# A change to a kernel

A Trainium2 kernel in Tile for eight cores. Each change is traced through the code before it is run; then its result is given, and at the end why.

## The inputs

From the reference program:

~~~python
kernel_name = 'mk_xattn_seq_d1_seqx_r4_04629a'
~~~

The reference program's inputs, by name, type and shape, before any split over the cores:

~~~text
x: bfloat16 [4, 1024, 256]
ctx_1024: bfloat16 [4, 77, 256]
L0_xattn_sa_ln_g: bfloat16 [256]
L0_xattn_sa_ln_b: bfloat16 [256]
L0_xattn_sa_in_w: bfloat16 [768, 256]
L0_xattn_sa_in_b: bfloat16 [768]
L0_xattn_sa_out_w: bfloat16 [256, 256]
L0_xattn_sa_out_b: bfloat16 [256]
L0_xattn_ca_q_ln_g: bfloat16 [256]
L0_xattn_ca_q_ln_b: bfloat16 [256]
L0_xattn_ca_kv_ln_g: bfloat16 [256]
L0_xattn_ca_kv_ln_b: bfloat16 [256]
L0_xattn_ca_in_w: bfloat16 [768, 256]
L0_xattn_ca_in_b: bfloat16 [768]
L0_xattn_ca_out_w: bfloat16 [256, 256]
L0_xattn_ca_out_b: bfloat16 [256]
L0_xattn_moe_ln_g: bfloat16 [256]
L0_xattn_moe_ln_b: bfloat16 [256]
L0_xattn_router_w: bfloat16 [8, 256]
L0_xattn_router_b: bfloat16 [8]
L0_xattn_e_fc1_w: bfloat16 [8, 1024, 256]
L0_xattn_e_fc1_b: bfloat16 [8, 1024]
L0_xattn_e_fc2_w: bfloat16 [8, 256, 1024]
L0_xattn_e_fc2_b: bfloat16 [8, 256]
~~~

## The kernel

This version passes the check below.

~~~python
import concourse.bass as bass
import concourse.tile as tile
from concourse import mybir
from concourse.masks import make_identity
BF = mybir.dt.bfloat16
F32 = mybir.dt.float32
U32 = mybir.dt.uint32
ACT = mybir.ActivationFunctionType
ALU = mybir.AluOpType
AX = mybir.AxisListType
P = 128
D = 256
S = 1024
OWN = 512
H = 16
NE = 8
FF = 1024
KC = 77
PRE = "L0_xattn_"
def input_shard_spec():
    b = ("core_a", "core_b")
    return {"x": (b, None, None), "ctx_1024": (b, None, None)}
def kernel(tc, ins, outs):
    nc = tc.nc
    w = {k[len(PRE):]: v for k, v in ins.items() if k.startswith(PRE)}
    with (
        tc.sbuf_pool(name="const", bufs=1) as cp,
        tc.sbuf_pool(name="work", bufs=2) as wp,
        tc.psum_pool(name="psum", bufs=1) as pp,
    ):
        Kernel(nc, tc, ins, w, outs[0], cp, wp, pp).run()
class SaUnit:
    def __init__(self, k, t, hq, kc):
        self.k, self.t, self.hq, self.kc = k, t, hq, kc
    def scores(self):
        k, kc = self.k, self.kc
        self.sc = k.big()
        for b in range(2):
            k.nc.tensor.matmul(self.sc[:, b, :].rearrange("p (h q) -> p h q", h=4), k.kT[:, self.hq, kc * P:(kc + 1) * P],
                               k.qM[:, self.hq, 4 * b:4 * b + 4, self.t * P:(self.t + 1) * P], start=True, stop=True)
    def exp(self):
        self.ex = self.k.wp.tile([P, 2, 512], BF, name="ex", tag="ex", bufs=4)
        self.k.nc.scalar.activation(self.ex[:], self.sc[:], ACT.Exp, scale=0.25)
    def av(self):
        k, kc, hq = self.k, self.kc, self.hq
        e = self.ex[:].rearrange("p a b -> p (a b)")
        if kc == 0:
            k.sa_acc = k.acc((P, 8, 32))
            k.nc.tensor.matmul(k.sa_acc[:].rearrange("p a b -> p (a b)"), k.zero[0:1, 0:P], k.zero[0:1, 0:256], start=True, stop=False)
        for h in range(8):
            k.nc.tensor.matmul(k.sa_acc[:, h, 0:17], e[:, h * P:(h + 1) * P], k.V[:, kc, hq * 8 + h, :], start=False, stop=kc == 7 and h == 7)
        if kc == 7:
            k.normalize(0, self.t, hq, k.sa_acc, k.a_tok)
            if hq == 1:
                k.side.append(k.chain(self.t))
class CaUnit:
    def __init__(self, k, t, hq, q2T):
        self.k, self.t, self.hq, self.q2T, self.done = k, t, hq, q2T, False
    def scores(self):
        k = self.k
        self.sc = k.big()
        f = self.sc[:].rearrange("p a b -> p (a b)")
        for h in range(8):
            k.nc.tensor.matmul(f[:KC, h * P:(h + 1) * P], k.k2M[:, self.hq, h, :], self.q2T[:, self.hq, :], start=True, stop=True)
    def exp(self):
        self.ex = self.k.wp.tile([P, 2, 512], BF, name="ex", tag="ex", bufs=4)
        self.k.nc.scalar.activation(self.ex[:KC], self.sc[:KC], ACT.Exp, scale=0.25)
    def av(self):
        k = self.k
        acc = k.misc((P, 8, 32))
        e = self.ex[:].rearrange("p a b -> p (a b)")
        for h in range(8):
            k.nc.tensor.matmul(acc[:, h, 0:17], e[:KC, h * P:(h + 1) * P], k.V2[:KC, self.hq * 8 + h, :], start=True, stop=True)
        k.normalize(1, self.t, self.hq, acc, k.a2_tok)
        self.done = True
class Kernel:
    def __init__(self, nc, tc, ins, w, out, cp, wp, pp):
        self.nc, self.tc, self.ins, self.w, self.out = nc, tc, ins, w, out
        self.cp, self.wp, self.pp = cp, wp, pp
        self.halves = pp.tile([P, 2, 256], F32, name="halves")
        self.turn = 0
    def big(self, shape=(P, 2, 512), dt=F32):
        return self.pp.tile(list(shape), dt, name="big", tag="big", bufs=3)
    def acc(self, shape=(P, 512), dt=F32):
        return self.pp.tile(list(shape), dt, name="acc", tag="acc", bufs=1)
    def misc(self, shape=(P, 256), dt=F32):
        self.turn = 1 - self.turn
        a = self.halves[:, self.turn, :]
        n = 1
        for d in shape[1:]:
            n *= d
        if dt != F32:
            a = a.bitcast(dt)
        a = a[0:shape[0], 0:n]
        if len(shape) == 3:
            a = a.rearrange("p (a b) -> p a b", a=shape[1])
        return a
    def const(self, shape, dt, name):
        return self.cp.tile(list(shape), dt, name=name)
    def run(self):
        self.load()
        E = mybir.EngineType
        with self.tc.manual_schedule(engines={E.PE, E.Activation, E.DVE, E.Pool}):
            self.start()
            self.attention()
            self.moe()
            self.gather()
    def load(self):
        nc, w = self.nc, self.w
        const = self.const
        x, ctx = self.ins["x"], self.ins["ctx_1024"]
        self.xs = const([P, 8, D], BF, "xs")
        self.vecE = const([3, D], BF, "vecE")
        self.vecL = const([7, D], BF, "vecL")
        self.wT = {nm: const([P, 2, 3 * D], BF, f"{nm}_wT") for nm in ("sa", "ca")}
        self.woT = {nm: const([P, 2, D], BF, f"{nm}_woT") for nm in ("sa", "ca")}
        self.bc = {}
        for nm in ("sa", "ca"):
            self.bc[nm, "v"] = const([P, D], BF, f"{nm}_vb")
            self.bc[nm, "o"] = const([P, D], BF, f"{nm}_ob")
        self.rb = const([P, NE], BF, "rb")
        self.rw = const([NE, D], BF, "rw")
        self.b1 = const([64, P], BF, "b1")
        self.b2 = const([NE, D], BF, "b2")
        self.cx = const([P, D], BF, "cx")
        self.w1T = const([P, NE, 2, FF], BF, "w1T")
        self.w2T = const([P, NE, 8, D], BF, "w2T")
        for i, k in enumerate(("sa_ln_g", "sa_ln_b")):
            nc.scalar.dma_start(out=self.vecE[i:i + 1, :], in_=w[k][:].unsqueeze(0))
        nc.scalar.dma_start(out=self.vecE[2:3, :], in_=w["sa_in_b"][0:256].unsqueeze(0))
        nc.scalar.preload_act_table_set("natural_log_exp_and_others")
        dma = nc.sync.dma_start
        for hf in range(2):
            dma(out=self.xs[:, hf * 4:(hf + 1) * 4, :], in_=x[0, hf * 512:(hf + 1) * 512, :].rearrange("(t p) d -> p t d", p=P))
        nc.sync.dma_start_transpose(self.wT["sa"][:], w["sa_in_w"][:, :])
        dma(out=self.bc["sa", "v"][:], in_=w["sa_in_b"][512:768].partition_broadcast(P))
        dma(out=self.cx[:KC, :], in_=ctx[0, :, :])
        for i, k in enumerate(("ca_q_ln_g", "ca_q_ln_b", "ca_kv_ln_g", "ca_kv_ln_b", "moe_ln_g", "moe_ln_b")):
            dma(out=self.vecL[i:i + 1, :], in_=w[k][:].unsqueeze(0))
        dma(out=self.vecL[6:7, :], in_=w["ca_in_b"][0:256].unsqueeze(0))
        nc.sync.dma_start_transpose(self.wT["ca"][:], w["ca_in_w"][:, :])
        dma(out=self.bc["ca", "v"][:], in_=w["ca_in_b"][512:768].partition_broadcast(P))
        dma(out=self.bc["sa", "o"][:], in_=w["sa_out_b"][:].partition_broadcast(P))
        dma(out=self.bc["ca", "o"][:], in_=w["ca_out_b"][:].partition_broadcast(P))
        nc.sync.dma_start_transpose(self.woT["sa"][:], w["sa_out_w"][:, :])
        nc.sync.dma_start_transpose(self.woT["ca"][:], w["ca_out_w"][:, :])
        dma(out=self.rb[:], in_=w["router_b"][:].partition_broadcast(P))
        dma(out=self.rw[:], in_=w["router_w"][:, :])
        dma(out=self.b1[:], in_=w["e_fc1_b"][:, :].rearrange("e (c p) -> (e c) p", p=P))
        dma(out=self.b2[:], in_=w["e_fc2_b"][:, :])
        for e in range(NE):
            nc.sync.dma_start_transpose(self.w1T[:, e], w["e_fc1_w"][e, :, :])
            nc.sync.dma_start_transpose(self.w2T[:, e], w["e_fc2_w"][e, :, :])
    def start(self):
        nc, const = self.nc, self.const
        pid = nc.partition_id()
        self.half = half = pid % 2
        self.ident = const([P, P], BF, "ident")
        make_identity(nc, self.ident[:])
        self.eps = const([P, 1], F32, "eps")
        nc.gpsimd.memset(self.eps[:], 1e-5)
        self.mask = const([P, 8], F32, "mask")
        nc.gpsimd.memset(self.mask[:], 1.0)
        nc.gpsimd.affine_select(out=self.mask[:], in_=self.mask[:], pattern=[[-16, 8]], compare_op=ALU.is_ge, fill=0.0, base=0, channel_multiplier=1)
        nc.gpsimd.affine_select(out=self.mask[:], in_=self.mask[:], pattern=[[16, 8]], compare_op=ALU.is_ge, fill=0.0, base=15, channel_multiplier=-1)
        self.V = const([P, 8, H, 17], BF, "V")
        nc.gpsimd.memset(self.V[:, :, :, 16:17], 1.0)
        self.V2 = const([P, H, 17], BF, "V2")
        nc.gpsimd.memset(self.V2[:, :, 16:17], 1.0)
        self.zero = const([P, 512], BF, "zero")
        nc.vector.memset(self.zero[:], 0.0)
        xh = const([P, 8, D], BF, "xh")
        nst = const([P, 8, 2], F32, "nst")
        mv = const([P, 8, 2], F32, "mv0")
        rs = const([P, 8], F32, "rs0")
        junk = const([P, D], F32, "junk")
        hT = self.hT = const([P, 2, S], BF, "hT")
        lnE = self.lnE = const([P, 2, 3], F32, "lnE")
        self.kT = const([P, 2, S], BF, "kT")
        self.qc = const([P, 2, OWN], BF, "qc")
        self.qM = const([P, 2, 8, OWN], BF, "qM")
        warm = self.big()
        for i in range(10):
            nc.tensor.matmul(warm[:, i % 2, :], self.zero[:, 0:P], self.zero[:], start=True, stop=True)
        def act_stats(t):
            nc.scalar.activation(junk[:], self.xs[:, t, :], ACT.Identity, scale=-1.0 / D, accum_out=nst[:, t, 0:1])
            nc.scalar.activation(junk[:], self.xs[:, t, :], ACT.Square, bias=nst[:, t, 0:1], accum_out=nst[:, t, 1:2])
        def xhat(t):
            if t < 6:
                nc.vector.tensor_scalar(xh[:, t, :], self.xs[:, t, :], mv[:, t, 0:1], rs[:, t:t + 1], ALU.subtract, ALU.mult)
            else:
                nc.vector.tensor_scalar(xh[:, t, :], self.xs[:, t, :], nst[:, t, 0:1], rs[:, t:t + 1], ALU.add, ALU.mult)
        def tr_half(hf):
            ps = self.big((P, 2, 512), BF)
            for t in range(4):
                for dc in range(2):
                    nc.tensor.transpose(ps[:, dc, t * P:(t + 1) * P], xh[:, hf * 4 + t, dc * P:(dc + 1) * P], self.ident[:])
            return ps
        def evac_half(hf, ps):
            dst = hT[:, :, hf * 512:(hf + 1) * 512]
            nc.vector.tensor_scalar(dst[:, 0], ps[:, 0, :], lnE[:, 0, 0:1], lnE[:, 0, 1:2], ALU.mult, ALU.add)
            nc.scalar.activation(dst[:, 1], ps[:, 1, :], ACT.Identity, scale=lnE[:, 1, 0:1], bias=lnE[:, 1, 1:2])
        act_stats(6)
        self.stats_many([self.xs[:, t, :] for t in range(4)], [mv[:, t, :] for t in range(4)])
        self.rstd(rs[:, 0:4], mv[:, 0:4, 1])
        act_stats(7)
        ps = self.misc((P, 2, 4), BF)
        for dc in range(2):
            nc.tensor.transpose(ps[:, dc, 0:3], self.vecE[:, dc * P:(dc + 1) * P], self.ident[:3, :3])
        self.stats_many([self.xs[:, t, :] for t in (4, 5)], [mv[:, t, :] for t in (4, 5)])
        self.rstd(rs[:, 4:6], mv[:, 4:6, 1])
        self.rstd(rs[:, 6:8], nst[:, 6:8, 1], scale=1.0 / D)
        for t in range(4):
            xhat(t)
        nc.vector.tensor_copy(lnE[:], ps[:, :, 0:3])
        p0 = tr_half(0)
        xhat(4)
        xhat(5)
        evac_half(0, p0)
        xhat(6)
        xhat(7)
        p1 = tr_half(1)
        evac_half(1, p1)
        k0 = self.k_mm(0, 0, self.big())
        self.q_proj(0, 0, 256)
        k1 = self.k_mm(0, 1, self.big())
        nc.scalar.activation(self.kT[:, 0, 0:512], k0[:, 0, :], ACT.Copy)
        self.q_mask(0, 0, 256, range(0, 6))
        for h in range(6, 8):
            nc.scalar.activation(self.qM[:, 0, h, 0:256], self.qc[:, 0, 0:256], ACT.Copy, scale=self.mask[:, h:h + 1])
        nc.vector.tensor_copy(self.kT[:, 0, 512:1024], k1[:, 0, :])
        self.xbo = const([P, 4, D], F32, "xbo")
        for t in range(4):
            nc.gpsimd.tensor_tensor(self.xbo[:, t, :], self.xs[:, bass.ds(half * 4 + t, 1), :].rearrange("p a d -> p (a d)"), self.bc["sa", "o"][:], ALU.add)
    def stats_many(self, xs, mvs):
        sts = []
        for xa in xs:
            st = self.wp.tile([P, 6], F32, name="st", tag="st", bufs=8)
            self.nc.vector.bn_stats(st[:], xa)
            sts.append(st)
        for st, mv in zip(sts, mvs):
            self.nc.vector.bn_aggr(mv, st[:])
    def stats(self, xa, mv, p=P):
        st = self.wp.tile([P, 6], F32, name="st", tag="st", bufs=8)
        self.nc.vector.bn_stats(st[:p], xa)
        self.nc.vector.bn_aggr(mv, st[:p])
    def rstd(self, r, var, scale=1.0, p=P):
        self.nc.scalar.activation(r, var, ACT.Ln, bias=self.eps[:p, 0:1], scale=scale)
        self.nc.scalar.activation(r, r, ACT.Exp, scale=-0.5)
    def k_mm(self, g, hf, ps):
        for dc in range(2):
            self.nc.tensor.matmul(ps[:, 0, :], self.wT["sa"][:, dc, D + g * P:D + (g + 1) * P], self.hT[:, dc, hf * 512:(hf + 1) * 512], start=dc == 0, stop=dc == 1)
        return ps
    def k_proj(self, g, c0):
        ps = self.misc()
        for dc in range(2):
            self.nc.tensor.matmul(ps[:], self.wT["sa"][:, dc, D + g * P:D + (g + 1) * P], self.hT[:, dc, c0:c0 + 256], start=dc == 0, stop=dc == 1)
        self.nc.vector.tensor_copy(self.kT[:, g, c0:c0 + 256], ps[:])
    def q_proj(self, g, c0, n):
        nc = self.nc
        ps = self.misc()
        for dc in range(2):
            nc.tensor.matmul(ps[:, :n], self.wT["sa"][:, dc, g * P:(g + 1) * P], self.hT[:, dc, bass.ds(self.half * OWN + c0, n)], start=dc == 0, stop=dc == 1)
        nc.vector.tensor_scalar(self.qc[:, g, c0:c0 + n], ps[:, :n], self.lnE[:, g, 2:3], None, ALU.add)
    def q_mask(self, g, c0, n, heads):
        for h in heads:
            self.nc.vector.tensor_scalar(self.qM[:, g, h, c0:c0 + n], self.qc[:, g, c0:c0 + n], self.mask[:, h:h + 1], None, ALU.mult)
    def v_proj(self, kt):
        nc = self.nc
        ps = self.misc()
        for dc in range(2):
            nc.tensor.matmul(ps[:, :D], self.hT[:, dc, kt * P:(kt + 1) * P], self.wT["sa"][:, dc, 2 * D:3 * D], start=dc == 0, stop=dc == 1)
        nc.vector.tensor_tensor(self.V[:, kt, :, 0:16], ps[:, :D].rearrange("p (h r) -> p h r", r=16),
                                self.bc["sa", "v"][:].rearrange("p (h r) -> p h r", r=16), ALU.add)
    def background(self):
        nc, const = self.nc, self.const
        for kt in range(2, 8):
            yield lambda: self.v_proj(kt)
        for c0 in range(0, S, 256):
            yield lambda: self.k_proj(1, c0)
        yield lambda: self.q_proj(1, 0, 256)
        yield lambda: self.q_mask(1, 0, 256, range(4))
        yield lambda: self.q_mask(1, 0, 256, range(4, 8))
        self.lnL = const([P, 2, 7], F32, "lnL")
        def vecs():
            ps = self.misc((P, 2, 8), BF)
            for dc in range(2):
                nc.tensor.transpose(ps[:, dc, 0:7], self.vecL[:, dc * P:(dc + 1) * P], self.ident[:7, :7])
            nc.vector.tensor_copy(self.lnL[:], ps[:, :, 0:7])
        yield vecs
        ch = const([P, D], BF, "ch")
        cT = const([P, 2, KC], BF, "cT")
        cmv = const([P, 2], F32, "cmv")
        crs = const([P, 1], F32, "crs")
        yield lambda: self.stats(self.cx[:KC, :], cmv[:KC, :], KC)
        def ctx_x():
            self.rstd(crs[:KC], cmv[:KC, 1:2], p=KC)
            nc.vector.tensor_scalar(ch[:KC, :], self.cx[:KC, :], cmv[:KC, 0:1], crs[:KC, 0:1], ALU.subtract, ALU.mult)
        yield ctx_x
        def ctx_t():
            ps = self.misc((P, 2, KC + 3), BF)
            for dc in range(2):
                nc.tensor.transpose(ps[:, dc, :KC], ch[:KC, dc * P:(dc + 1) * P], self.ident[:KC, :KC])
            for dc in range(2):
                nc.vector.tensor_scalar(cT[:, dc, :], ps[:, dc, :KC], self.lnL[:, dc, 2:3], self.lnL[:, dc, 3:4], ALU.mult, ALU.add)
        yield ctx_t
        kc2 = const([P, 2, KC], BF, "kc2")
        self.k2M = const([P, 2, 8, KC], BF, "k2M")
        def ctx_k():
            ps = self.misc((P, 2, 128))
            for g in range(2):
                for dc in range(2):
                    nc.tensor.matmul(ps[:, g, :KC], self.wT["ca"][:, dc, D + g * P:D + (g + 1) * P], cT[:, dc, :], start=dc == 0, stop=dc == 1)
            nc.vector.tensor_copy(kc2[:], ps[:, :, :KC])
        yield ctx_k
        def ctx_v():
            ps = self.misc()
            for dc in range(2):
                nc.tensor.matmul(ps[:KC, :D], cT[:, dc, :], self.wT["ca"][:, dc, 2 * D:3 * D], start=dc == 0, stop=dc == 1)
            nc.vector.tensor_tensor(self.V2[:KC, :, 0:16], ps[:KC, :D].rearrange("p (h r) -> p h r", r=16),
                                    self.bc["ca", "v"][:KC, :].rearrange("p (h r) -> p h r", r=16), ALU.add)
        yield ctx_v
        def k2mask(g):
            for h in range(8):
                nc.vector.tensor_scalar(self.k2M[:, g, h, :], kc2[:, g, :], self.mask[:, h:h + 1], None, ALU.mult)
        yield lambda: k2mask(0)
        yield lambda: k2mask(1)
        self.rwT = const([P, 2, NE], BF, "rwT")
        self.b1T = const([P, 64], F32, "b1T")
        def small():
            ps = self.misc((P, 128), BF)
            for dc in range(2):
                nc.tensor.transpose(ps[:, dc * NE:(dc + 1) * NE], self.rw[:, dc * P:(dc + 1) * P], self.ident[:NE, :NE])
            nc.tensor.transpose(ps[:, 64:128], self.b1[:, :], self.ident[:64, :64])
            nc.vector.tensor_copy(self.rwT[:], ps[:, 0:2 * NE].rearrange("p (c e) -> p c e", c=2))
            nc.vector.tensor_copy(self.b1T[:], ps[:, 64:128])
        yield small
        self.iota8 = const([P, NE], F32, "iota8")
        nc.gpsimd.iota(self.iota8[:], [[1, NE]], base=0, channel_multiplier=0, allow_small_or_imprecise_dtypes=True)
        yield lambda: self.q_proj(0, 256, 256)
        yield lambda: self.q_proj(1, 256, 256)
        for g in range(2):
            for hh in range(4):
                yield lambda: self.q_mask(g, 256, 256, range(2 * hh, 2 * hh + 2))
    def attention(self):
        nc, const = self.nc, self.const
        for nm, dt in (("x2", F32), ("x2o", F32), ("x3", F32), ("h3", BF)):
            setattr(self, nm, const([P, 4, D], dt, nm))
        self.h3T = const([P, 2, OWN], BF, "h3T")
        self.a_tok = const([P, 4, H, 16], BF, "a_tok")
        self.a2_tok = const([P, 4, H, 16], BF, "a2_tok")
        self.gate = const([P, 4, NE], F32, "gate")
        self.den = const([P, 2, 4, H], F32, "den")
        self.rcp = const([P, 2, 4, H], F32, "rcp")
        order = ((0, 0), (1, 0), (0, 1), (1, 1), (2, 0), (2, 1), (3, 0), (3, 1))
        self.stream = [SaUnit(self, t, hq, kc) for t, hq in order for kc in range(8)]
        self.stream.reverse()
        self.urgent = []
        self.side = [self.background()]
        self.fifo = []
        for i in range(3):
            self.issue()
            if i < 2:
                self.v_proj(i)
        while self.fifo or self.side:
            if self.fifo:
                u = self.fifo.pop(0)
                u.exp()
                self.issue()
                u.av()
            for g in list(self.side):
                step = next(g, None)
                if step is None:
                    self.side.remove(g)
                else:
                    step()
            if not self.fifo:
                self.issue()
    def issue(self):
        if self.urgent:
            u = self.urgent.pop(0)
        elif self.stream:
            u = self.stream.pop()
        else:
            return
        u.scores()
        self.fifo.append(u)
    def normalize(self, which, t, hq, acc, dst):
        nc = self.nc
        den = self.den[:, which, t, hq * 8:hq * 8 + 8]
        rcp = self.rcp[:, which, t, hq * 8:hq * 8 + 8]
        nc.vector.reciprocal(rcp, acc[:, :, 16])
        nc.vector.tensor_tensor(dst[:, t, hq * 8:hq * 8 + 8, :], acc[:, :, 0:16], rcp.unsqueeze(2).broadcast_to([P, 8, 16]), ALU.mult)
        nc.vector.tensor_copy(den, acc[:, :, 16])
    def chain(self, t):
        nc, wp = self.nc, self.wp
        st = {}
        q0 = t * P
        def tr(src):
            ps = self.misc((P, 2, P), BF)
            for dc in range(2):
                nc.tensor.transpose(ps[:, dc, :], src[:, dc * P:(dc + 1) * P], self.ident[:])
            st["ps"] = ps
        def tr_a(src):
            tr(src[:, t].rearrange("p h r -> p (h r)"))
            aT = wp.tile([P, 2, P], BF, name="aT", tag="aT", bufs=2)
            nc.vector.tensor_copy(aT[:], st["ps"][:])
            st["aT"] = aT
        def outp(nm, res, dst):
            ps = self.misc((P, D))
            for dc in range(2):
                nc.tensor.matmul(ps[:], st["aT"][:, dc, :], self.woT[nm][:, dc, :], start=dc == 0, stop=dc == 1)
            nc.vector.tensor_tensor(dst[:, t, :], ps[:], res[:, t, :], ALU.add)
            mv = wp.tile([P, 2], F32, name="mv", tag="mv", bufs=2)
            self.stats(dst[:, t, :], mv[:])
            st["mv"] = mv
        def xhat(src):
            r = wp.tile([P, 1], F32, name="rstd", tag="rstd", bufs=2)
            self.rstd(r[:], st["mv"][:, 1:2])
            xh = wp.tile([P, D], BF, name="xhc", tag="xhc", bufs=2)
            nc.vector.tensor_scalar(xh[:], src[:, t, :], st["mv"][:, 0:1], r[:], ALU.subtract, ALU.mult)
            st["xh"] = xh
        def tr_h(dst, i):
            tr(st["xh"])
            for dc in range(2):
                nc.vector.tensor_scalar(dst(dc), st["ps"][:, dc, :], self.lnL[:, dc, i:i + 1], self.lnL[:, dc, i + 1:i + 2], ALU.mult, ALU.add)
        yield lambda: tr_a(self.a_tok)
        yield lambda: outp("sa", self.xbo, self.x2)
        yield lambda: xhat(self.x2)
        nc.gpsimd.tensor_tensor(self.x2o[:, t, :], self.x2[:, t, :], self.bc["ca", "o"][:], ALU.add)
        h2T = wp.tile([P, 2, P], BF, name="h2T", tag="h2T", bufs=2)
        yield lambda: tr_h(lambda dc: h2T[:, dc, :], 0)
        q2T = wp.tile([P, 2, P], BF, name="q2T", tag="q2T", bufs=2)
        def q2p():
            ps = self.misc((P, 2, P))
            for g in range(2):
                for dc in range(2):
                    nc.tensor.matmul(ps[:, g, :], self.wT["ca"][:, dc, g * P:(g + 1) * P], h2T[:, dc, :], start=dc == 0, stop=dc == 1)
            for g in range(2):
                nc.vector.tensor_scalar(q2T[:, g, :], ps[:, g, :], self.lnL[:, g, 6:7], None, ALU.add)
        yield q2p
        us = [CaUnit(self, t, hq, q2T) for hq in range(2)]
        self.urgent += us
        while not us[1].done:
            yield lambda: None
        yield lambda: tr_a(self.a2_tok)
        yield lambda: outp("ca", self.x2o, self.x3)
        yield lambda: xhat(self.x3)
        yield lambda: tr_h(lambda dc: self.h3T[:, dc, q0:q0 + P], 4)
        lg = wp.tile([P, NE], F32, name="lg", tag="lg", bufs=2)
        mx = wp.tile([P, 8], F32, name="mx", tag="mx", bufs=2)
        ix = wp.tile([P, 8], U32, name="ix", tag="ix", bufs=2)
        ixf = wp.tile([P, 2], F32, name="ixf", tag="ixf", bufs=2)
        d = wp.tile([P, 4], F32, name="dd", tag="dd", bufs=2)
        g1 = wp.tile([P, NE], F32, name="g1", tag="g1", bufs=2)
        def logits():
            ps = self.misc()
            for dc in range(2):
                nc.tensor.matmul(ps[:, :NE], self.h3T[:, dc, t * P:(t + 1) * P], self.rwT[:, dc, :], start=dc == 0, stop=dc == 1)
            nc.vector.tensor_tensor(lg[:], ps[:, :NE], self.rb[:], ALU.add)
            nc.vector.max_with_indices(mx[:], ix[:], lg[:])
            nc.vector.tensor_tensor(d[:, 0:1], mx[:, 1:2], mx[:, 0:1], ALU.subtract)
            nc.vector.tensor_copy(ixf[:], ix[:, 0:2])
        yield logits
        def gates():
            nc.scalar.activation(d[:, 1:2], d[:, 0:1], ACT.Exp)
            nc.vector.tensor_scalar(d[:, 2:3], d[:, 1:2], 1.0, None, ALU.add)
            nc.vector.reciprocal(d[:, 2:3], d[:, 2:3])
            nc.vector.tensor_tensor(d[:, 3:4], d[:, 1:2], d[:, 2:3], ALU.mult)
            nc.vector.tensor_scalar(g1[:], self.iota8[:], ixf[:, 0:1], d[:, 2:3], ALU.is_equal, ALU.mult)
            nc.vector.tensor_scalar(self.gate[:, t, :], self.iota8[:], ixf[:, 1:2], d[:, 3:4], ALU.is_equal, ALU.mult)
            nc.vector.tensor_tensor(self.gate[:, t, :], self.gate[:, t, :], g1[:], ALU.add)
        yield gates
    def moe(self):
        nc, const, wp = self.nc, self.const, self.wp
        gT = const([NE, OWN], BF, "gT")
        gbf = const([P, 4, NE], BF, "gbf")
        nc.vector.tensor_copy(gbf[:], self.gate[:])
        ps = self.big((NE, OWN), BF)
        for t in range(4):
            nc.tensor.transpose(ps[:, t * P:(t + 1) * P], gbf[:, t, :], self.ident[:])
        nc.vector.tensor_copy(gT[:], ps[:])
        y = const([P, 4, D], F32, "y")
        for t in range(4):
            ps = self.misc()
            nc.tensor.matmul(ps[:, :D], gT[:, t * P:(t + 1) * P], self.b2[:, :], start=True, stop=True)
            nc.vector.tensor_tensor(y[:, t, :], ps[:, :D], self.x3[:, t, :], ALU.add)
        for e in range(NE):
            h1 = wp.tile([P, 8, OWN], BF, name="h1", tag="h1", bufs=2)
            for c2 in range(4):
                pb = self.big()
                for cc in range(2):
                    c = c2 * 2 + cc
                    for dc in range(2):
                        nc.tensor.matmul(pb[:, cc, :], self.w1T[:, e, dc, c * P:(c + 1) * P], self.h3T[:, dc, :], start=dc == 0, stop=dc == 1)
                    nc.scalar.activation(h1[:, c, :], pb[:, cc, :], ACT.Gelu, bias=self.b1T[:, e * 8 + c:e * 8 + c + 1])
            for t in range(4):
                ps = self.acc() if t % 2 else self.misc()
                for c in range(8):
                    nc.tensor.matmul(ps[:, :D], h1[:, c, t * P:(t + 1) * P], self.w2T[:, e, c, :], start=c == 0, stop=c == 7)
                nc.vector.scalar_tensor_tensor(y[:, t, :], ps[:, :D], self.gate[:, t, e:e + 1], y[:, t, :], ALU.mult, ALU.add)
        self.yb = const([P, 4, D], BF, "yb")
        for t in range(4):
            nc.vector.tensor_copy(self.yb[:, t, :], y[:, t, :])
    def gather(self):
        nc, tc = self.nc, self.tc
        every = self.const([P, 8, 1024], BF, "every")
        with tc.collective(replica_groups=[list(range(8))], shared_outs=[every[:]], sems=1) as cc:
            (recv,) = cc.sems
            inc = cc.remote_dma_broadcast_einops(every[:], self.yb[:].rearrange("p t d -> p (t d)"), remote_sem=recv, repeat="R p f -> S p R f")
            cc.wait_inc(recv, inc, acquire=[every[:]])
        for r in range(8):
            nc.sync.dma_start(out=self.out[r // 2, (r % 2) * 512:(r % 2 + 1) * 512, :].rearrange("(t p) d -> p t d", p=P),
                              in_=every[:, r, :].rearrange("p (t d) -> p t d", t=4))
~~~

## The check

Each version is built for the chip and then run in the instruction-level simulator with its race detector on. The run must end, and the outputs must be finite and agree with the reference within bounds. A version can fail by a data race, a semaphore race, a deadlock, NaN or inf, wrong values, a read of memory that it has not written, or a refusal by the build. The simulator fills memory that was never written with NaN and refuses most reads of bytes that still belong to an earlier tile. Tile gives a tile its slot at its first write; tiles of one tag take their slots in the order in which the code first writes them, while other ready work may be reordered; a deadlock over slots is found when the kernel is built.

## Change 1, to the kernel above

~~~diff
--- before.py
+++ after.py
@@ -262,9 +262,9 @@
         for dc in range(2):
             nc.tensor.matmul(ps[:, :n], self.wT["sa"][:, dc, g * P:(g + 1) * P], self.hT[:, dc, bass.ds(self.half * OWN + c0, n)], start=dc == 0, stop=dc == 1)
         nc.vector.tensor_scalar(self.qc[:, g, c0:c0 + n], ps[:, :n], self.lnE[:, g, 2:3], None, ALU.add)
-    def q_mask(self, g, c0, n, heads):
+    def q_mask(self, g, c0, n, heads, eng=None):
         for h in heads:
-            self.nc.vector.tensor_scalar(self.qM[:, g, h, c0:c0 + n], self.qc[:, g, c0:c0 + n], self.mask[:, h:h + 1], None, ALU.mult)
+            (eng or self.nc.vector).tensor_scalar(self.qM[:, g, h, c0:c0 + n], self.qc[:, g, c0:c0 + n], self.mask[:, h:h + 1], None, ALU.mult)
     def v_proj(self, kt):
         nc = self.nc
         ps = self.misc()
@@ -293,6 +293,8 @@
         cmv = const([P, 2], F32, "cmv")
         crs = const([P, 1], F32, "crs")
         yield lambda: self.stats(self.cx[:KC, :], cmv[:KC, :], KC)
+        yield None
+        yield None
         def ctx_x():
             self.rstd(crs[:KC], cmv[:KC, 1:2], p=KC)
             nc.vector.tensor_scalar(ch[:KC, :], self.cx[:KC, :], cmv[:KC, 0:1], crs[:KC, 0:1], ALU.subtract, ALU.mult)
@@ -322,7 +324,7 @@
         yield ctx_v
         def k2mask(g):
             for h in range(8):
-                nc.vector.tensor_scalar(self.k2M[:, g, h, :], kc2[:, g, :], self.mask[:, h:h + 1], None, ALU.mult)
+                nc.gpsimd.tensor_scalar(self.k2M[:, g, h, :], kc2[:, g, :], self.mask[:, h:h + 1], None, ALU.mult)
         yield lambda: k2mask(0)
         yield lambda: k2mask(1)
         self.rwT = const([P, 2, NE], BF, "rwT")
@@ -341,7 +343,7 @@
         yield lambda: self.q_proj(1, 256, 256)
         for g in range(2):
             for hh in range(4):
-                yield lambda: self.q_mask(g, 256, 256, range(2 * hh, 2 * hh + 2))
+                yield lambda: self.q_mask(g, 256, 256, range(2 * hh, 2 * hh + 2), nc.gpsimd)
     def attention(self):
         nc, const = self.nc, self.const
         for nm, dt in (("x2", F32), ("x2o", F32), ("x3", F32), ("h3", BF)):
@@ -369,10 +371,10 @@
                 self.issue()
                 u.av()
             for g in list(self.side):
-                step = next(g, None)
-                if step is None:
+                step = next(g, self)
+                if step is self:
                     self.side.remove(g)
-                else:
+                elif step is not None:
                     step()
             if not self.fifo:
                 self.issue()
@@ -424,8 +426,11 @@
             tr(st["xh"])
             for dc in range(2):
                 nc.vector.tensor_scalar(dst(dc), st["ps"][:, dc, :], self.lnL[:, dc, i:i + 1], self.lnL[:, dc, i + 1:i + 2], ALU.mult, ALU.add)
+        yield None
         yield lambda: tr_a(self.a_tok)
         yield lambda: outp("sa", self.xbo, self.x2)
+        yield None
+        yield None
         yield lambda: xhat(self.x2)
         nc.gpsimd.tensor_tensor(self.x2o[:, t, :], self.x2[:, t, :], self.bc["ca", "o"][:], ALU.add)
         h2T = wp.tile([P, 2, P], BF, name="h2T", tag="h2T", bufs=2)
@@ -439,12 +444,16 @@
             for g in range(2):
                 nc.vector.tensor_scalar(q2T[:, g, :], ps[:, g, :], self.lnL[:, g, 6:7], None, ALU.add)
         yield q2p
+        yield None
         us = [CaUnit(self, t, hq, q2T) for hq in range(2)]
         self.urgent += us
         while not us[1].done:
-            yield lambda: None
+            yield None
+        yield None
         yield lambda: tr_a(self.a2_tok)
         yield lambda: outp("ca", self.x2o, self.x3)
+        yield None
+        yield None
         yield lambda: xhat(self.x3)
         yield lambda: tr_h(lambda dc: self.h3T[:, dc, q0:q0 + P], 4)
         lg = wp.tile([P, NE], F32, name="lg", tag="lg", bufs=2)
@@ -462,6 +471,8 @@
             nc.vector.tensor_tensor(d[:, 0:1], mx[:, 1:2], mx[:, 0:1], ALU.subtract)
             nc.vector.tensor_copy(ixf[:], ix[:, 0:2])
         yield logits
+        yield None
+        yield None
         def gates():
             nc.scalar.activation(d[:, 1:2], d[:, 0:1], ACT.Exp)
             nc.vector.tensor_scalar(d[:, 2:3], d[:, 1:2], 1.0, None, ALU.add)
~~~

### Trace

1. Hunks in order.
- `q_mask` gains `eng`; the default stays VectorE. Touches `qM`, `qc`, `mask`.
- Two `yield None` in `background` before `ctx_x`; every later step slips by two trips.
- `k2mask` moves to GpSimd: writes `k2M`, reads `kc2`, `mask`.
- The last eight `q_mask` steps (columns 256:512 of `qM`) move to GpSimd.
- The side loop uses `self` as end marker and skips `None`.
- `chain` gains idle yields: one before `tr_a`, two after each `outp`, one after `q2p`, one after the wait loop, two after `logits`. Touches the timing of tags `aT`, `mv`, `h2T`, `q2T` and of the `halves` turn.

2. Legal operands on GpSimd? The Trainium skill, page "PSUM — Partial Sum Buffer", states that GpSimd has no PSUM access. `qc`, `qM`, `kc2`, `k2M`, `mask` all come from `const`, the SBUF pool. `mask` is written in `start` by GpSimd memset and two selects; Tile places the waits on it. Operands are legal.

3. The loop: `next(g, self)` returns `self` only on exhaustion, `None` is skipped, and `yield None` in the wait loop replaces an empty lambda. Termination holds while `us[1].done` gets set, which `CaUnit.av` does.

4. Unit positions. Three units are issued before the loop. Loop trip i runs exp and av of position i, issues the scores of position i+3, then runs one step of each side generator. Stream index s = 8·group + kc. Groups: (0,0) 0-7, (1,0) 8-15, (0,1) 16-23, (1,1) 24-31, (2,0) 32-39, (2,1) 40-47, (3,0) 48-55, (3,1) 56-63. Each urgent unit pushes later ones back one position.

5. Background steps after the change, step n at trip n: `v_proj` 0-5, `k_proj` 6-9, `q_proj(1,0,256)` 10, masks 11-12, `vecs` 13, `stats` 14, idle 15-16, `ctx_x` 17, `ctx_t` 18, `ctx_k` 19, `ctx_v` 20, `k2mask` 21-22, `small` 23, `q_proj(0,256,256)` 24, `q_proj(1,256,256)` 25, masks of g=0 at 26-29 (two heads each), masks of g=1 at 30-33. Before the change the g=0 masks ran at 24-27. Steps 0-14 are unmoved, so s=16 (issued at trip 13) still follows the masks at 11-12.

6. chain(0) is appended in av of position 23, trip 23, and steps on that same trip because `list(self.side)` is taken after `u.av()`.
- Before: `tr_a` 23, `outp` 24, `xhat` 25, `tr_h` 26, `q2p` 27, `self.urgent += us` at 28. The two units issue at trips 29 and 30, positions 32 and 33, so s=32 takes position 34 and issues at trip 31.
- After: idle 23, `tr_a` 24, `outp` 25, idle 26-27, `xhat` 28, `tr_h` 29, `q2p` 30, idle 31, urgent at 32. The units issue at trips 33 and 34.

7. So nothing delays s=32 any longer. Trip 29 issues position 32 = s=32, unit (t=2, hq=0, kc=0). Its scores read `k.qM[:, self.hq, 4 * b:4 * b + 4, self.t * P:(self.t + 1) * P]`: `qM[:, 0, 0:4, 256:384]` for b=0 and `qM[:, 0, 4:8, 256:384]` for b=1.

8. Who has written those bytes by then? `start` writes `qM[:, 0, h, 0:256]` only. The background masks for columns 256:512, g=0: heads 0-1 at trip 26, 2-3 at 27, 4-5 at 28, 6-7 at 29. Within a trip the lines run `u.exp()`, `self.issue()`, `u.av()`, and only then `for g in list(self.side)`. At trip 29 the scores matmul for b=1 is traced before the mask step for heads 6-7. The read of `qM[:, 0, 6:8, 256:384]` has no earlier writer in the code.

9. Recount of the background index, since one trip decides it: 6 + 4 + 1 + 2 = 13 steps (0-12); `vecs`, `stats` (13, 14); two idle (15, 16); four ctx steps (17-20); two `k2mask` (21, 22); `small` (23); two `q_proj` (24, 25); masks from 26, hh=3 at 29. The `iota` call carries no yield. For the issue trip: the three preloop calls give s=0,1,2; trip 0 gives s=3; trip 29 gives s=32, with `urgent` empty until trip 32. Both counts stand. In the earlier version the last mask (27) preceded the read (31) by four trips.

10. What does the machine do? Tile tracks dependencies from access history in trace order. The matmul is first to touch those bytes, so the later GpSimd write is ordered after it as write-after-read. No race arises; the matmul reads never-written `qM` on every schedule. `qM` is its own const tile, partly written, so these bytes hold NaN fill or an earlier occupant's contents.

11. Following the NaN if the read is let through: columns for heads 6, 7 of `sc[:, 1, :]` become NaN, Exp keeps NaN, av adds it into `sa_acc[:, 6:8, 0:17]`, `normalize` carries it to `a_tok[:, 2]`, and `tr_a` and `outp` spread it to `x2[:, 2, :]`, rows 256-383 of each core's output. s=33, issued at trip 30, reads written data, but the accumulator is already spoiled at kc=0.

12. Remaining reads. `k2M` (trips 21-22) and `V2` (20) precede the first `CaUnit` at 33. `lnL` (13) precedes `tr_h` at 29. `rwT` (23) and `iota8` (traced at 24) precede `logits`. Masks of g=1 end at trip 33; s=40 issues after trip 37. All written first.

13. `halves` via `misc`: each step takes a half, writes it and reads it within that step (`tr_a`, `tr_h`, `outp`, `CaUnit.av`), so idle trips leave no half pending across another `misc` call.

14. Tags with `bufs=2`. chain(0): CaUnits at positions 36, 37, done at 37. chain(1) starts at trip 31: `tr_a` 32, `outp` 33, `xhat` 36, `tr_h` 37, `q2p` 38. `mv` of chain(1) lives 33-36; chain(0)'s second `mv` starts near 39; `q2T` has at most two live. chain(2) starts near trip 51, after chains 0 and 1 release theirs. No slot cycle is visible.

15. Weighing. The fault of steps 7-10 is certain on every schedule: a TensorE read of `qM[:, 0, 6:8, 256:384]` one step before its writer. Nothing earlier fails the build. The first event is a read of memory never written; NaN in the output follows if the simulator reports only the result. The forecast is the unwritten read, with NaN second.

Verdict before the run: it reads memory that it has not written, or goes out of bounds (chance of passing: 3 in 100).

### Result

The version read memory that it had not written, or went out of bounds.

~~~text
concourse.bass_interp.WorkerFailure: Worker process crashed during simulation: 1 (exit code 1), 2 (exit code 1), 3 (exit code 1), 4 (exit code 1), 5 (exit code 1), 6 (exit code 1), 7 (exit code 1), 8 (exit code 1)
Worker 1 raised RuntimeError: Attempt to read data for sbuf tensor qM_199 (id: 39) accessed memory that's partially uninitialized
(The other workers' errors are in this exception's `raised`, and on stderr.)
~~~

## Trying a fix

Steps 7 to 9 found this fault: the `qM_199` that worker 1 reports as partially uninitialized is `self.qM`, whose heads 6 and 7 of columns 256:384 are read at trip 29, before that trip's mask step. A repair must bring that step to trip 28; deferring `small` keeps every idle trip.

~~~diff
--- before.py
+++ after.py
@@ -337,5 +337,4 @@
             nc.vector.tensor_copy(self.rwT[:], ps[:, 0:2 * NE].rearrange("p (c e) -> p c e", c=2))
             nc.vector.tensor_copy(self.b1T[:], ps[:, 64:128])
-        yield small
         self.iota8 = const([P, NE], F32, "iota8")
         nc.gpsimd.iota(self.iota8[:], [[1, NE]], base=0, channel_multiplier=0, allow_small_or_imprecise_dtypes=True)
@@ -345,4 +344,5 @@
             for hh in range(4):
                 yield lambda: self.q_mask(g, 256, 256, range(2 * hh, 2 * hh + 2), nc.gpsimd)
+        yield small
     def attention(self):
         nc, const = self.nc, self.const
~~~

With `small` last, the two `q_proj` steps run at trips 23 and 24 and the g=0 masks at 25 to 28, before the scores of trip 29. The g=1 masks end at 32, before trip 39. `small` runs at 33, while the first `logits` comes at 44 and `b1T` waits for `moe`. The margin is one trip, but order is fixed by the code. Storage is unchanged; a second fault hidden behind the first remains the main risk. Chance of passing: 91 in 100.

The patched version passed the check.

The pass confirms that with `small` last, the read of `qM` at trip 29 finds every head written; the patched version was not run on a chip. The patch cures the fault and gives up no GpSimd mask and no idle trip, only `small` at trip 23. "A repair must bring that step to trip 28" is too narrow: an earlier trip, or a later issue of that unit, would also do. The code shows no other place to mend.

## Why change 1 failed

The order comes from the code, where each trip runs `self.issue()` before `for g in list(self.side)`; under Tile, the SBUF bytes that a matmul reads need a writer traced before it.

In the passing kernel two urgent `CaUnit`s, issued at trips 29 and 30, held unit (t=2, hq=0, kc=0) back to trip 31, four trips after the last g=0 mask. Either shift alone, the two idle yields in `background` or the ones in `chain`, leaves the writer first (recounted, not run).

A chip would be harmed too: the matmul would score heads 6-7 from stale SBUF bytes (not run).

The trace in hindsight. Steps 7 to 9 decided it, and both counts of step 9 hold. Step 10 rested on Tile ordering accesses in trace order, with no printed line behind it; the message and the pass agree with it. The first result settles the doubt of steps 10 and 15: the simulator stops at the read of `qM`, so the NaN path of step 11 was not run. The trace named no second fault and none showed: the patched version keeps the GpSimd masks and the idle yields that steps 2, 13 and 14 cleared. Step 14 is wrong in one clause: chain(1) has not released all its tiles when chain(2) starts at trip 51, since it takes `lg`, `mx`, `ix`, `ixf` and `d` at trip 52 and `g1` at 55, and uses the last of them in `gates` at 55. This is harmless, because chain(0) has finished with those tags at trip 47 and chain(2) takes them only after its own `CaUnit`s, well after trip 55.

To carry over. When idle yields are added to generators that a loop interleaves by hand, recount the trip of each producer and of its first consumer, including consumers that move earlier because an urgent unit no longer delays them. On a tie, the order of the lines inside the loop body decides.
